# A change to a kernel

A Trainium2 kernel in Tile for eight cores. Each change is traced through the code before it is run; then its result is given, and at the end why.

## The inputs

From the reference program:

~~~python
kernel_name = 'mk_early_fusion_d1_tok_img1024_r4_cbb99f'
~~~

The reference program's inputs, by name, type and shape, before any split over the cores:

~~~text
x: bfloat16 [8, 3, 128, 128]
txt: bfloat16 [8, 128, 256]
L0_tok_ln1_g: bfloat16 [768]
L0_tok_ln1_b: bfloat16 [768]
L0_tok_W: bfloat16 [768, 256]
L0_tok_b: bfloat16 [256]
L0_tok_ln2_g: bfloat16 [256]
L0_tok_ln2_b: bfloat16 [256]
L0_attn_norm_g: bfloat16 [256]
L0_attn_norm_b: bfloat16 [256]
L0_attn_Wq: bfloat16 [256, 1024]
L0_attn_Wkv: bfloat16 [256, 2048]
L0_attn_q_scale: bfloat16 [64]
L0_attn_k_scale: bfloat16 [64]
L0_attn_null_kv: bfloat16 [16, 4, 64]
L0_attn_Wout: bfloat16 [1024, 256]
L0_ffn_W_up: bfloat16 [1024, 256]
L0_ffn_W_down: bfloat16 [256, 1024]
L0_ffn_W_q: bfloat16 [512, 256]
L0_ffn_keys: bfloat16 [4, 64, 2, 64]
L0_ffn_down_embed: bfloat16 [1024, 256]
L0_ffn_up_embed: bfloat16 [1024, 256]
~~~

## The kernel

This version passes the check below. Parts that the changes do not touch are left out, as marked.

~~~python
import math
import concourse.bass as bass
import concourse.tile as tile
from concourse import mybir
from concourse.replica_groups import get_cc_xor_peer_info
F32 = mybir.dt.float32
BF = mybir.dt.bfloat16
AF = mybir.ActivationFunctionType
OP = mybir.AluOpType
AX = mybir.AxisListType
PSUM = bass.MemoryType.PSUM
EPS = 1e-5
LN2 = math.log(2.0)
def input_shard_spec():
    s = ("core_a", "core_b", "hbm")
    return {"x": (s, None, None, None), "txt": (s, None, None)}
def kernel(tc, ins, outs):
    nc = tc.nc
    PE, V, A, G, SP = nc.tensor, nc.vector, nc.scalar, nc.gpsimd, nc.sync
    out = outs[0]
    with tc.tile_pool(name="cp", bufs=1) as cp:
        ps_cm = tc.tile_pool(name="ps", bufs=1, space=PSUM)
        pp = ps_cm.__enter__()
        def sb(shape, dt, name):
            return cp.tile(shape, dt, name=name)
        def s1(dt=F32):
            return pp.tile([128, 512 if dt == F32 else 1024], dt, name="s1", tag="s1", bufs=2)
        def d2(dt=F32):
            return pp.tile([128, 2, 512 if dt == F32 else 1024], dt, name="d2", tag="d2", bufs=3)
        def mm(o, l, r, start, stop, **kw):
            return PE.matmul(o, lhsT=l, rhs=r, start=start, stop=stop, **kw)
# ... lines 32 to 43 left out
        A.dma_start(out=txt[:], in_=ins["txt"][0])
        A.dma_start(out=stage2[0:2, :], in_=ins["L0_attn_norm_g"].rearrange("(k p) -> k p", p=128))
        A.dma_start(out=stage2[2:4, :], in_=ins["L0_attn_norm_b"].rearrange("(k p) -> k p", p=128))
# ... lines 47 to 85 left out
        ue = sb([128, 8, 256], BF, "ue")
# ... lines 87 to 92 left out
        G.affine_select(out=b16v, in_=b16v, pattern=[[-16, 8], [0, 16]], compare_op=OP.is_ge, fill=0.0, base=0, channel_multiplier=1)
        G.affine_select(out=b16v, in_=b16v, pattern=[[16, 8], [0, 16]], compare_op=OP.is_ge, fill=0.0, base=15, channel_multiplier=-1)
        ident = sb([128, 128], BF, "ident")
        V.memset(ident[:], 1.0)
        G.affine_select(out=ident[:], in_=ident[:], pattern=[[-1, 128]], compare_op=OP.is_equal, fill=0.0, base=0, channel_multiplier=1)
# ... lines 98 to 110 left out
        V.tensor_scalar(out=lb[:, 0:1], in0=hcol[:, 0:1], scalar1=0.5 * LN2, scalar2=8 * LN2 + 3 * LN2 + 0.5 * LN2, op0=OP.mult, op1=OP.add)
# ... lines 112 to 114 left out
        G.affine_select(out=indT[:], in_=indT[:], pattern=[[-2, 8], [-1, 2], [0, 64]], compare_op=OP.is_equal, fill=0.0, base=0, channel_multiplier=1)
# ... lines 116 to 121 left out
        G.tensor_copy(out=dtx[:, 2], in_=dtx[:, 0])
        G.affine_select(out=dtx[:, 0, 66:194], in_=dtx[:, 0, 66:194], pattern=[[-1, 128]], compare_op=OP.is_ge, fill=-1e30, base=0, channel_multiplier=1)
        G.tensor_copy(out=dtx[:, 1], in_=dtx[:, 0])
# ... lines 125 to 148 left out
        G.tensor_copy(out=mrx[:], in_=mrt[:, 0])
# ... lines 150 to 164 left out
        ident2 = sb([128, 64], BF, "ident2")
        G.tensor_copy(out=ident2[0:64], in_=ident[0:64, 0:64])
        G.tensor_copy(out=ident2[64:128], in_=ident[64:128, 64:128])
        xT = sb([128, 2, 194], BF, "xT")
        V.memset(xT[:, :, 64:66], 0.0)
        xnT = sb([128, 2, 192], BF, "xnT")
        def ln_stats(h, n, P, key, two=False):
            st = sb([P, 6], F32, "st" + key)
            V.bn_stats(out=st[:], in_=h)
# ... lines 174 to 185 left out
        def ln_apply(o, h, mv, r):
            V.tensor_scalar(out=o, in0=h, scalar1=mv[:, 0:1], scalar2=r, op0=OP.subtract, op1=OP.mult)
# ... lines 188 to 203 left out
        wupT = sb([128, 2, 1024], BF, "wupT")
        wdT = sb([128, 8, 2, 128], BF, "wdT")
        def bn(h, P, key):
            st = sb([P, 6], F32, "st" + key)
            V.bn_stats(out=st[:], in_=h)
            mv = sb([P, 2], F32, "mv" + key)
            V.bn_aggr(out=mv[:], in_=st[:])
            return mv
        def bn_var(mv, P, key, two):
            vv = sb([P, 2], F32, "vv" + key)
            V.tensor_scalar(out=vv[:, 0:1], in0=mv[:, 1:2], scalar1=1.0, scalar2=EPS, op0=OP.mult, op1=OP.add)
            if two:
                V.tensor_scalar(out=vv[:, 1:2], in0=mv[:, 1:2], scalar1=1.0 + EPS, scalar2=EPS * EPS, op0=OP.mult, op1=OP.add)
            return vv
        def bn_rs(vv, P, key, k):
            lv = sb([P, 2], F32, "lv" + key)
            A.activation(out=lv[:, 0:k], in_=vv[:, 0:k], func=AF.Ln)
            r = sb([P, 2], F32, "r" + key)
            A.activation(out=r[:, 0:k], in_=lv[:, 0:k], func=AF.Exp, scale=-0.5)
            return r
        def norm_apply(h, mv, r, P, key):
            res = []
            for i in range(2):
                o = sb([P, 256], BF, "xx%s%d" % (key, i))
                ln_apply(o[:], h, mv, r[:, i : i + 1])
                res.append(o)
            return res
        def norm_tpose(srcs, P):
            t = s1(BF)
            for i, src in enumerate(srcs):
                for k in range(2):
                    j = 2 * i + k
                    PE.transpose(t[:, j * 128 : j * 128 + P], src[:, k * 128 : k * 128 + 128], ident[0:P, 0:P])
            return t
        def norm_evac(t, P, col, ncol):
            A.copy(out=xT[:, :, col : col + P], in_=t[:, 0:256].rearrange("p (k c) -> p k c", k=2)[:, :, 0:P])
            for k in range(2):
                i = t[:, 256 + k * 128 : 256 + k * 128 + P]
                g, b = vec[:, 32 + k : 33 + k], vec[:, 34 + k : 35 + k]
                if P == 64 and k == 0:
                    V.tensor_scalar(out=xnT[:, k, ncol : ncol + P], in0=i, scalar1=g, scalar2=b, op0=OP.mult, op1=OP.add)
                else:
                    A.activation(out=xnT[:, k, ncol : ncol + P], in_=i, func=AF.Identity, scale=g, bias=b)
        def proj(o, w, src, c, cs):
            for k in range(2):
                mm(o, w[:, k, c * 128 : c * 128 + 128], src[:, k, cs], k == 0, k == 1)
        def rowsums(o, s, cs):
            for c in range(8):
                mm(o, ind[:, 16 - 2 * c : 144 - 2 * c], s[:, c, cs], c == 0, c == 7)
        def rsq(o, ssp, n, key):
            ssb = sb([16, 192], F32, "ssb" + key)
            V.tensor_scalar(out=ssb[:, 0:n], in0=ssp[0:16, 0:n], scalar1=1e-24, scalar2=65536.0, op0=OP.max, op1=OP.mult)
            A.activation(out=ssb[:, 0:n], in_=ssb[:, 0:n], func=AF.Ln)
            for dst, lo, hi, qi in o:
                A.activation(out=dst, in_=ssb[:, lo:hi], func=AF.Exp, scale=-0.5, bias=lb[:, qi : qi + 1])
        def spread(o, rinv, c):
            mm(o, indT[:, c].rearrange("p a b -> p (a b)"), rinv, True, True)
        def hats(hat, raw, t, qi):
            V.scalar_tensor_tensor(out=hat, in0=t, scalar=vec[:, qi : qi + 1], in1=raw, op0=OP.mult, op1=OP.mult)
        def vproj(stream, half):
            P, c0, dst = (128, 66, vtxt) if stream == "x" else (64, 0, vimg)
            t = s1()
            for k in range(2):
                mm(t[0:P, :], xT[:, k, c0 : c0 + P], wkv[:, k, 1024 + half * 512 : 1536 + half * 512], k == 0, k == 1)
            return lambda: A.copy(out=dst[0:P, half * 8 : half * 8 + 8, 0:64], in_=t[0:P, :].rearrange("p (h d) -> p h d", h=8))
        def u_rows(dst, src, k):
            return (lambda j: src[:, j, k * 128 : k * 128 + 128]), (lambda q: dst[:, k, q * 512 : q * 512 + 512])
        def u_down(i):
            return (
                (lambda j: wdn[:, j % 2, (i * 4 + j // 2) * 128 : (i * 4 + j // 2) * 128 + 128]),
                (lambda q: wdT[:, i * 4 + q * 2 : i * 4 + q * 2 + 2].rearrange("p a k d -> p (a k d)")))
        def u_query():
            return (
                (lambda j: wqf[:, j % 4, (j // 4) * 128 : (j // 4) * 128 + 128]),
                (lambda q: wqT[:, q].rearrange("q (h p n) -> q p h n", h=4, p=2)))
        def wpair(*units):
            t = d2(BF)
            for i, u in enumerate(units):
                for j in range(8):
                    PE.transpose(t[:, i, j * 128 : j * 128 + 128], u[0](j), ident[:])
            def evac(copy, *n):
                for k in n:
                    o = units[k // 2][1](k % 2)
                    i = t[:, k // 2, (k % 2) * 512 : (k % 2) * 512 + 512]
                    if len(o.shape) == 4:
                        i = i.rearrange("q (p h n) -> q p h n", h=4, p=2)
                    copy(out=o, in_=i)
            return evac
        ENG = mybir.EngineType
# ... lines 293 to 299 left out
        def warm(n):
            for i in range(n):
                mm(wu[:, 0, 0:256], ident[:], txt[:], True, True)
        warm(3)
        A.activation(out=xsq[:], in_=xn[:], func=AF.Square)
        V.tensor_reduce(out=sst[:, 0], in_=xn[:].rearrange("p c (w q) -> p w c q", q=16), axis=AX.XY, op=OP.add)
        V.tensor_reduce(out=sst[:, 1], in_=xsq[:].rearrange("p c (w q) -> p w c q", q=16), axis=AX.XY, op=OP.add)
# ... lines 307 to 311 left out
        V.tensor_tensor(out=var[:], in0=m2[:, 0], in1=m2[:, 0], op=OP.mult)
        V.scalar_tensor_tensor(out=var[:], in0=m2[:, 1], scalar=EPS, in1=var[:], op0=OP.add, op1=OP.subtract)
        V.tensor_scalar_max(var[:], var[:], EPS)
        rs1 = sb([128, 8], F32, "rs1")
        A.activation(out=rs1[:], in_=var[:], func=AF.Ln)
        A.activation(out=rs1[:], in_=rs1[:], func=AF.Exp, scale=-0.5)
# ... lines 318 to 320 left out
        V.scalar_tensor_tensor(out=nmr[:], in0=m2[:, 0], scalar=-1.0, in1=rs1[:], op0=OP.mult, op1=OP.mult)
# ... lines 322 to 334 left out
        V.tensor_copy(out=vec[:, 32:64], in_=sm[:, 0:32])
        V.tensor_copy(out=gb[:], in_=sm[:, 32:64])
        tp = s1(BF)
        for w in range(4):
            PE.transpose(tp[:, w * 128 : w * 128 + 128], xr[:, 2 * w : 2 * w + 2].rearrange("p a b -> p (a b)"), ident[:])
        xx = norm_apply(txt[:], mvx, rx, 128, "x")
        xg = sb([128, 8, 4, 16], BF, "xg")
        for w in range(4):
            V.tensor_tensor(
                out=xg[:, :, w],
                in0=tp[:, w * 128 : w * 128 + 128].rearrange("p (h f) -> p h f", h=8),
                in1=gb[:, 16:32].unsqueeze(1).to_broadcast([128, 8, 16]), op=OP.mult,
            )
        xgv = xg[:].rearrange("p h w f -> p (h w) f")
        V.tensor_tensor(out=xgv, in0=xgv, in1=gb[:, 0:16].unsqueeze(1).to_broadcast([128, 32, 16]), op=OP.add)
        norm_evac(norm_tpose(xx, 128), 128, 66, 64)
        warm(4)
        kx = d2()
        for c in range(8):
            proj(kx[:, c // 4, (c % 4) * 128 : (c % 4) * 128 + 128], wkv, xT, c, slice(66, 194))
        for b in range(2):
            A.copy(out=kraw[:, b * 4 : b * 4 + 4, 66:194], in_=kx[:, b].rearrange("p (c n) -> p c n", c=4))
            kr = kraw[:, b * 4 : b * 4 + 4, 66:194]
            V.tensor_tensor(out=sk[:, b * 4 : b * 4 + 4, 66:194], in0=kr, in1=kr, op=OP.mult)
        yp = wu[:, 1]
        for f in range(16):
            for par in range(2):
                K = 49 if f == 0 else 48
                mm(yp[par * 32 : par * 32 + 32, 0:256], xgv[par * 64 : par * 64 + K, :, f], wt[par * 64 : par * 64 + K, f], f == 0, f == 15)
        nk = s1()
        for c in range(8):
            mm(nk[:, c * 2 : c * 2 + 2], nullk[:, c * 128 : c * 128 + 128], ident[0:2, 0:2], True, True)
        A.copy(out=kraw[:, :, 64:66], in_=nk[:, 0:16].rearrange("p (c n) -> p c n", c=8))
        V.tensor_tensor(out=sk[:, :, 64:66], in0=kraw[:, :, 64:66], in1=kraw[:, :, 64:66], op=OP.mult)
        eq = wpair(u_query())
        eq(A.copy, 0, 1)
        qx = d2()
        for c in range(8):
            proj(qx[:, c // 4, (c % 4) * 128 : (c % 4) * 128 + 128], wq, xnT, c, slice(64, 192))
        ssk = s1()
        rowsums(ssk[:, 0:130], sk, slice(64, 194))
        y = yp[0:64, 0:256]
        mvt = bn(y, 64, "t2")
        vvt = bn_var(mvt, 64, "t2", False)
        rt = bn_rs(vvt, 64, "t2", 1)
        himg = sb([64, 256], F32, "himg")
        V.scalar_tensor_tensor(out=himg[:], in0=y, scalar=mvt[:, 0:1], in1=g2b[:, 0], op0=OP.subtract, op1=OP.mult)
        def qcopy(b):
            A.copy(out=qraw[:, b * 4 : b * 4 + 4, 64:192], in_=qx[:, b].rearrange("p (c n) -> p c n", c=4))
        def qsquare(b):
            qr = qraw[:, b * 4 : b * 4 + 4, 64:192]
            V.tensor_tensor(out=sq[:, b * 4 : b * 4 + 4, 64:192], in0=qr, in1=qr, op=OP.mult)
        qcopy(0)
        V.scalar_tensor_tensor(out=himg[:], in0=himg[:], scalar=rt[:, 0:1], in1=g2b[:, 1], op0=OP.mult, op1=OP.add)
        rsq([(rinvx[0:16, 1, 0:130], 0, 130, 1)], ssk, 130, "kx")
        mvi = bn(himg[:], 64, "ai")
        vvi = bn_var(mvi, 64, "ai", True)
        ri = bn_rs(vvi, 64, "ai", 2)
        km = s1(BF)
        PE.transpose(km[:, 256:288], stage3[:], ident[0:32, 0:32])
        for i in range(2):
            PE.transpose(km[:, i * 128 : i * 128 + 128], keys[:, i], ident[:])
        warm(8)
        hk = d2()
        for c in range(8):
            spread(hk[:, c // 4, (c % 4) * 128 : (c % 4) * 128 + 128], rinvx[:, 1, 2:130], c)
        V.tensor_copy(out=vec[:, 0:32], in_=km[:, 256:288])
        qsquare(0)
        qcopy(1)
        A.copy(out=kT[:].rearrange("p h k -> p (h k)"), in_=km[:, 0:256])
        xi = [sb([64, 256], BF, "xi%d" % i) for i in range(2)]
        ti = []
        for i in range(2):
            ti.append(s1(BF))
            ln_apply(xi[i][:], himg[:], mvi, ri[:, i : i + 1])
            for k in range(2):
                PE.transpose(ti[i][:, k * 128 : k * 128 + 64], xi[i][:, k * 128 : k * 128 + 128], ident[0:64, 0:64])
            if i == 0:
                A.copy(out=xT[:, :, 0:64], in_=ti[0][:, 0:256].rearrange("p (k c) -> p k c", k=2)[:, :, 0:64])
        for k in range(2):
            V.tensor_scalar(out=xnT[:, k, 0:64], in0=ti[1][:, k * 128 : k * 128 + 64], scalar1=vec[:, 32 + k : 33 + k], scalar2=vec[:, 34 + k : 35 + k], op0=OP.mult, op1=OP.add)
        qsquare(1)
        def khx(b):
            hats(khat[:, b * 4 : b * 4 + 4, 66:194], kraw[:, b * 4 : b * 4 + 4, 66:194], hk[:, b].rearrange("p (c n) -> p c n", c=4), 1)
        kqi = d2()
        for c in range(8):
            proj(kqi[:, 0, c * 64 : c * 64 + 64], wkv, xT, c, slice(0, 64))
        ssq = s1()
        rowsums(ssq[:, 0:128], sq, slice(64, 192))
        ki, qi_ = (kqi[:, i].rearrange("p (c n) -> p c n", c=8) for i in range(2))
        A.activation(out=sk[:, :, 0:64], in_=ki, func=AF.Square)
        for c in range(8):
            proj(kqi[:, 1, c * 64 : c * 64 + 64], wq, xnT, c, slice(0, 64))
        khx(0)
        rsq([(rinvx[0:16, 0, 0:128], 0, 128, 0)], ssq, 128, "qx")
        A.activation(out=sq[:, :, 0:64], in_=qi_, func=AF.Square)
        khx(1)
        ssi = s1()
        rowsums(ssi[:, 0:64], sk, slice(0, 64))
        hq = d2()
        for c in range(8):
            spread(hq[:, c // 4, (c % 4) * 128 : (c % 4) * 128 + 128], rinvx[:, 0, 0:128], c)
        rowsums(ssi[:, 64:128], sq, slice(0, 64))
        A.copy(out=kraw[:, :, 0:64], in_=ki)
        nh = s1()
        for c in range(8):
            spread(nh[:, c * 2 : c * 2 + 2], rinvx[:, 1, 0:2], c)
        hats(khat[:, :, 64:66], kraw[:, :, 64:66], nh[:, 0:16].rearrange("p (c n) -> p c n", c=8), 1)
        rsq([(rinvi[0:16, 1], 0, 64, 1), (rinvi[0:16, 0], 64, 128, 0)], ssi, 128, "i")
        def qhx(b):
            hats(qhat[:, b * 4 : b * 4 + 4, 64:192], qraw[:, b * 4 : b * 4 + 4, 64:192], hq[:, b].rearrange("p (c n) -> p c n", c=4), 0)
        qhx(0)
        qhx(1)
        A.copy(out=qraw[:, :, 0:64], in_=qi_)
        vx = [vproj("x", i) for i in range(2)]
        hi_ = d2()
        for i in (1, 0):
            for c in range(8):
                spread(hi_[:, 1 - i, c * 64 : c * 64 + 64], rinvi[:, i], c)
        for b in range(2):
            cs = slice(b * 4, b * 4 + 4)
            hats(khat[:, cs, 0:64], kraw[:, cs, 0:64], hi_[:, 0, b * 256 : b * 256 + 256].rearrange("p (c n) -> p c n", c=4), 1)
            hats(qhat[:, cs, 0:64], qraw[:, cs, 0:64], hi_[:, 1, b * 256 : b * 256 + 256].rearrange("p (c n) -> p c n", c=4), 0)
        vx[0]()
        vx[1]()
        G.memset(kbd[:], 0.0)
        G.tensor_copy(out=kbd[0:64, :, 0:64], in_=kT[0:64])
        G.tensor_copy(out=kbd[64:128, :, 64:128], in_=kT[64:128])
        for h in range(4):
            G.tensor_copy(out=kc[0:64, h], in_=kT[0:64, h, 0:16].unsqueeze(2).to_broadcast([64, 16, 64]))
            G.tensor_copy(out=kc[64:128, h], in_=kT[64:128, h].unsqueeze(1).to_broadcast([64, 16, 64]))
        G.memset(evx[:], 0.0)
        G.memset(evi[:], 0.0)
        pim = sb([66, 16, 192], BF, "pim")
        ptx = sb([128, 16, 128], BF, "ptx")
        oT = sb([128, 8, 192], BF, "oT")
        kw = dict(skip_group_check=True)
        mTs = {}
        def att_max(g):
            t = d2()
            for b in range(2):
                mm(t[:, b, 0:388].rearrange("p (c n) -> p c n", c=2), ident[:], dtx[:, 0:2], True, False, **kw)
                mm(t[:, b, 388:454], ident[:], dim[:], False, False, **kw)
            for c2 in range(2):
                for b in range(2):
                    c = g * 2 + c2
                    rr = slice(b * 64, b * 64 + 64)
                    mm(t[:, b, c2 * 194 : c2 * 194 + 194], qhat[rr, c, 64:192], khat[rr, c, :], False, False, **kw)
            for c2 in range(2):
                for b in range(2):
                    c = g * 2 + c2
                    rr = slice(b * 64, b * 64 + 64)
                    mm(t[rr, c2, 388:454], qhat[rr, c, 0:64], khat[rr, c, 0:66], False, True, **kw)
            mi = cp.tile([128, 2], F32, name="mi", bufs=2)
            V.tensor_reduce(out=mi[:], in_=t[:, :, 388:454], axis=AX.X, op=OP.max, negate=True)
            V.tensor_reduce(
                out=mpt[g][:].rearrange("p (b c) -> p b c", b=2)[:, :, g * 2 : g * 2 + 2],
                in_=t[:, :, 0:388].rearrange("p b (c n) -> p b c n", c=2), axis=AX.X, op=OP.max, negate=True)
            V.tensor_tensor(
                out=mpi[g][:].rearrange("p (b c) -> p b c", b=2)[:, :, g * 2 : g * 2 + 2],
                in0=mi[:].unsqueeze(1).to_broadcast([128, 2, 2]), in1=hm[:].unsqueeze(2).to_broadcast([128, 2, 2]), op=OP.mult)
        def att_mt(g):
            t = s1()
            mm(t[:, 0:64], mpi[g][:], ident2[:], True, False, **kw)
            mm(t[:, 64:192], mpt[g][:], ident[:], False, True, **kw)
            mT = cp.tile([128, 192], BF, name="mT", bufs=2)
            V.tensor_copy(out=mT[:], in_=t[:, 0:192])
            mTs[g] = mT
        def att_exp(g):
            mT = mTs[g]
            for c2 in range(2):
                c = g * 2 + c2
                t = d2()
                for b in range(2):
                    rr = slice(b * 64, b * 64 + 64)
                    mm(t[0:66, b, 0:192], khat[rr, c, 0:66], qhat[rr, c, :], True, False, **kw)
                    mm(t[0:66, b, 0:192], sel[rr, c, 0:66], mT[rr, :], False, False, **kw)
                    mm(t[0:66, b, 0:64], mlt[rr, 2, 0:66], mrt[rr, 1], False, True, **kw)
                    mm(t[:, b, 192:320], khat[rr, c, 66:194], qhat[rr, c, 64:192], True, False, **kw)
                    mm(t[:, b, 192:320], sel[rr, c, 66:194], mT[rr, 64:192], False, False, **kw)
                    mm(t[:, b, 192:256], mlt[rr, 0], mrx[rr, :], False, False, **kw)
                    mm(t[:, b, 256:320], mlt[rr, 1], mrt[rr, 0], False, True, **kw)
                for b in range(2):
                    h = 2 * c + b
                    sl = 2.0 ** (-(h + 1) / 2)
                    A.activation(out=pim[:, h], in_=t[0:66, b, 0:192], func=AF.Exp, scale=sl)
                    A.activation(out=ptx[:, h], in_=t[:, b, 192:320], func=AF.Exp, scale=sl)
        osx = [sb([128, 4, 64], BF, "osx%d" % i) for i in range(2)]
        osi = [sb([128, 4, 64], BF, "osi%d" % i) for i in range(2)]
        for i in range(2):
            V.memset(osi[i][:], 0.0)
        def att_av(g):
            if g < 3:
                ox, oi = s1(), s1()
            else:
                oo = d2()
                ox, oi = oo[:, 0], oo[:, 1]
            for hh in range(4):
                h = g * 4 + hh
                sl = slice(hh * 65, hh * 65 + 65)
                mm(ox[:, sl], pim[:, h, 64:192], vimg[:, h], True, False)
                mm(ox[:, sl], ptx[:, h], vtxt[:, h], False, True)
                mm(oi[:, sl], pim[:, h, 0:128], vimg[:, h], True, True)
            for o, os_, P in ((ox, osx[g % 2], 128), (oi, osi[g % 2], 64)):
                ov = o[0:P, 0:260].rearrange("p (h d) -> p h d", h=4)
                rz = cp.tile([128, 4], F32, name="rz", bufs=4)
                V.reciprocal(out=rz[0:P], in_=ov[:, :, 64])
                V.tensor_tensor(out=os_[0:P], in0=ov[:, :, 0:64], in1=rz[0:P].unsqueeze(2).to_broadcast([P, 4, 64]), op=OP.mult)
        def att_tt(g):
            tt = s1(BF)
            for i, o in enumerate((osi, osx)):
                for c2 in range(2):
                    j = c2 * 256 + i * 64
                    PE.transpose(tt[:, j : j + 128], o[g % 2][:, 2 * c2 : 2 * c2 + 2].rearrange("p h d -> p (h d)"), ident[:])
            A.copy(out=oT[:, g * 2 : g * 2 + 2], in_=tt[:, 0:512].rearrange("p (c n) -> p c n", c=2)[:, :, 0:192])
        def att_out(g):
            for i, ts in ((0, slice(64, 192)), (1, slice(0, 128))):
                for c in (g * 2, g * 2 + 1):
                    mm(hps[:, i, 0:256], oT[:, c, ts], wout[:, c], c == 0, c == 7)
# ... lines 554 to 569 left out
        att_av(1)
        att_exp(3)
        att_tt(1)
        hps = d2()
        att_out(0)
        att_av(2)
        att_av(3)
        e1 = wpair(u_rows(deT, de, 0), u_rows(deT, de, 1))
        att_tt(2)
        att_out(1)
        att_tt(3)
        e1(V.tensor_copy, 0, 1, 2, 3)
        att_out(2)
        att_out(3)
        e2 = wpair(u_rows(wupT, wup, 0), u_rows(wupT, wup, 1))
        e2(A.copy, 0, 1)
        e3 = wpair(u_down(0), u_down(1))
        wu = s1()
        for i in range(6):
            mm(wu[:, 0:256], ident[:], txt[:], True, True)
        h2x = sb([128, 256], F32, "h2x")
        h2i = sb([64, 256], F32, "h2i")
        x2x = sb([128, 256], BF, "x2x")
        x2i = sb([64, 256], BF, "x2i")
        x2T = sb([128, 2, 256], BF, "x2T")
        V.tensor_tensor(out=h2x[:], in0=hps[:, 0, 0:256], in1=txt[:], op=OP.add)
        mvfx = bn(h2x[:], 128, "fx")
        vvfx = bn_var(mvfx, 128, "fx", False)
        rfx = bn_rs(vvfx, 128, "fx", 1)
        e2(A.copy, 2, 3)
        front.__exit__(None, None, None)
        front = tc.manual_schedule(engines={ENG.PE, ENG.DVE, ENG.Activation, ENG.Pool})
        front.__enter__()
        V.tensor_tensor(out=h2i[:], in0=hps[0:64, 1, 0:256], in1=himg[:], op=OP.add)
        stfi = sb([64, 6], F32, "stfi")
        V.bn_stats(out=stfi[:], in_=h2i[:])
        ln_apply(x2x[:], h2x[:], mvfx, rfx[:, 0:1])
        mvfi = sb([64, 2], F32, "mvfi")
        V.bn_aggr(out=mvfi[:], in_=stfi[:])
        rfi = bn_rs(bn_var(mvfi, 64, "fi", False), 64, "fi", 1)
        t = s1(BF)
        for k in range(2):
            PE.transpose(t[:, k * 128 : k * 128 + 128], x2x[:, k * 128 : k * 128 + 128], ident[:])
        V.tensor_copy(out=x2T[:, :, 128:256], in_=t[:, 0:256].rearrange("p (k c) -> p k c", k=2))
        ln_apply(x2i[:], h2i[:], mvfi, rfi[:, 0:1])
        qT = sb([128, 4, 192], BF, "qT")
        tq = s1()
        for h in range(4):
            for k in range(2):
                mm(tq[:, h * 128 : h * 128 + 128], wqT[:, k, h * 128 : h * 128 + 128], x2T[:, k, 128:256], k == 0, k == 1)
        A.copy(out=qT[:, :, 64:192], in_=tq[:].rearrange("p (c n) -> p c n", c=4))
        t = s1(BF)
        for k in range(2):
            PE.transpose(t[:, k * 128 : k * 128 + 64], x2i[:, k * 128 : k * 128 + 128], ident[0:64, 0:64])
        V.tensor_copy(
            out=x2T[:, :, 0:128].rearrange("p k (a n) -> p k a n", a=2),
            in_=t[:, 0:256].rearrange("p (k c) -> p k c", k=2)[:, :, 0:64].unsqueeze(2).to_broadcast([128, 2, 2, 64]))
        simx = s1()
        for h in range(4):
            mm(simx[:, h * 128 : h * 128 + 128], qT[:, h, 64:192], kbd[:, h], True, True)
        dx = sb([128, 1024], BF, "dx")
        di = sb([128, 1024], BF, "di")
        def dproj(c0):
            t = d2()
            for b in range(2):
                for k in range(2):
                    mm(t[:, b, :], x2T[:, k, c0 : c0 + 128], deT[:, k, b * 512 : b * 512 + 512], k == 0, k == 1)
            return t
        def devac(dst, t):
            for b in range(2):
                A.copy(out=dst[:, b * 512 : b * 512 + 512], in_=t[:, b])
        e3(V.tensor_copy, 0, 1, 2, 3)
        tqi = s1()
        for h in range(4):
            for k in range(2):
                mm(tqi[:, h * 64 : h * 64 + 64], wqT[:, k, h * 128 : h * 128 + 128], x2T[:, k, 0:64], k == 0, k == 1)
        A.copy(out=qT[:, :, 0:64], in_=tqi[:, 0:256].rearrange("p (c n) -> p c n", c=4))
        tdx = dproj(128)
        devac(dx, tdx)
        simi = s1()
        for h in range(4):
            hh, s = h % 2, h // 2
            mm(simi[hh * 64 : hh * 64 + 64, s * 128 : s * 128 + 128], qT[:, h, 0:64], kbd[:, h], True, True)
        def topk_max(sim, nh, key):
            sv = sim[:, 0 : nh * 128].rearrange("p (h c) -> p h c", h=nh)
            x16 = sb([128, nh, 16], F32, "x16" + key)
            ys = sb([128, nh, 16], F32, "ys" + key)
            for h in range(nh):
                V.max(out=x16[:, h, 0:8], in_=sv[:, h, 0:16])
                V.max(out=x16[:, h, 8:16], in_=sv[:, h, 16:64])
                V.max(out=ys[:, h, 0:8], in_=sv[:, h, 64:128])
            return x16, ys
        def topk(x16, ys, nh, key):
            y8, s8 = ys[:, :, 0:8], ys[:, :, 8:16]
            cand = sb([128, nh, 16, 8], F32, "cand" + key)
            V.tensor_tensor(out=cand[:], in0=x16[:].unsqueeze(3).to_broadcast([128, nh, 16, 8]), in1=y8.unsqueeze(2).to_broadcast([128, nh, 16, 8]), op=OP.add)
            for h in range(nh):
                V.max(out=s8[:, h], in_=cand[:, h].rearrange("p a b -> p (a b)"))
            nmx = sb([128, nh], F32, "nmx" + key)
            V.tensor_scalar_mul(nmx[:], s8[:, :, 0], -1.0)
            thr = sb([128, nh], F32, "thr" + key)
            V.tensor_reduce(out=thr[:], in_=ys[:], axis=AX.X, op=OP.max, apply_absolute_value=True)
            V.scalar_tensor_tensor(out=thr[:], in0=thr[:], scalar=-4e-6, in1=s8[:, :, 7], op0=OP.mult, op1=OP.add)
            arg = sb([128, nh, 72], F32, "arg" + key)
            nb = nmx[:].unsqueeze(2)
            eng = G if key == "x" else V
            eng.tensor_tensor(out=arg[:, :, 0:8], in0=s8, in1=nb.to_broadcast([128, nh, 8]), op=OP.add)
            eng.tensor_tensor(out=arg[:, :, 8:72], in0=cand[:, :, 8:16].rearrange("p h a b -> p h (a b)"), in1=nb.to_broadcast([128, nh, 64]), op=OP.add)
            return cand, s8, thr, nmx, arg
        def rest_exp(top, nh, key):
            ex = sb([128, nh, 72], F32, "ex" + key)
            A.activation(out=ex[:], in_=top[4][:], func=AF.Exp)
            return ex
        def denom(ex, nh, key):
            z = sb([128, nh], F32, "z" + key)
            V.tensor_reduce(out=z[:], in_=ex[:, :, 0:8], axis=AX.X, op=OP.add)
            rz = sb([128, nh], F32, "rzf" + key)
            V.reciprocal(out=rz[:], in_=z[:])
            return rz
        def rest(top, ex, rz, d, nh, key):
            cand, s8 = top[0:2]
            rd = sb([128, nh], F32, "rd" + key)
            V.tensor_tensor(out=rd[:], in0=rz[:], in1=d[:, 1023:1024].to_broadcast([128, nh]), op=OP.mult)
            hi = sb([128, nh, 64], F32, "hi" + key)
            V.tensor_tensor(out=hi[:], in0=cand[:, :, 8:16].rearrange("p h a b -> p h (a b)"), in1=s8[:, :, 7:8].to_broadcast([128, nh, 64]), op=OP.is_ge)
            G.tensor_tensor(out=hi[:], in0=hi[:], in1=ex[:, :, 8:72], op=OP.mult)
            G.tensor_tensor(out=hi[:], in0=hi[:], in1=rd[:].unsqueeze(2).to_broadcast([128, nh, 64]), op=OP.mult)
            return hi
        def scores(key, s):
            t = d2()
            for b in range(2):
                if key == "x":
                    mm(t[:, b, :], qT[:, s, 64:192], kc[:, s].rearrange("p x y -> p (x y)")[:, b * 512 : b * 512 + 512], True, True)
                else:
                    for hh in range(2):
                        h = 2 * s + hh
                        mm(t[hh * 64 : hh * 64 + 64, b, :], qT[:, h, 0:64], kc[:, h].rearrange("p x y -> p (x y)")[:, b * 512 : b * 512 + 512], True, True)
            return t
        es, ws = {}, {}
        def expo(t, top, key, s):
            e = sb([128, 1024], BF, "e%s%d" % (key, s))
            A.activation(out=e[:].rearrange("p (b n) -> p b n", b=2), in_=t[:], func=AF.Exp, bias=top[3][:, s : s + 1])
            es[key, s] = e
        def pick(t, top, d, key, s):
            w = sb([128, 1024], BF, "w%s%d" % (key, s))
            V.scalar_tensor_tensor(
                out=w[:].rearrange("p (b n) -> p b n", b=2), in0=t[:], scalar=top[2][:, s : s + 1],
                in1=d[:].rearrange("p (b n) -> p b n", b=2), op0=OP.is_ge, op1=OP.mult)
            ws[key, s] = w
        def mult(key, s, eng):
            eng.tensor_tensor(out=ws[key, s][:], in0=ws[key, s][:], in1=es[key, s][:], op=OP.mult)
        def silu(**k):
            return A.activation(func=AF.Silu, **k)
        act = sb([128, 8, 192], BF, "act")
        def upproj(half):
            t = d2()
            for a4 in range(4):
                a = half * 4 + a4
                o = t[:, a4 // 2, (a4 % 2) * 192 : (a4 % 2) * 192 + 192]
                for k in range(2):
                    mm(o, wupT[:, k, a * 128 : a * 128 + 128], x2T[:, k, 64:256], k == 0, k == 1)
            return t
        def upact(half, t):
            silu(out=act[:, half * 4 : half * 4 + 4].rearrange("p (b c) n -> p b c n", b=2), in_=t[:, :, 0:384].rearrange("p b (c n) -> p b c n", c=2))
        def dense(half):
            for f, cs, P in ((fx, slice(64, 192), 128), (fi, slice(0, 64), 64)):
                for a in range(half * 4, half * 4 + 4):
                    mm(f[0:P, 0:256], act[:, a, cs], wdT[:, a].rearrange("p k d -> p (k d)"), a == 0, False, skip_group_check=True)
        vs = {}
        def hisum(key, hi):
            v = sb([128, 1], F32, "vsum" + key)
            silu(out=hi[:], in_=hi[:], accum_out=v[:])
            vs[key] = v
        def wsilu(key, s, rz):
            w = ws[key, s]
            silu(out=w[:], in_=w[:], scale=rz[:, s : s + 1])
            if s == (3 if key == "x" else 0):
                V.tensor_tensor(out=w[:, 1023:1024], in0=w[:, 1023:1024], in1=vs[key][:], op=OP.add)
        topx = topk(*topk_max(simx, 4, "x"), 4, "x")
        tdi = dproj(0)
        devac(di, tdi)
        sx0 = scores("x", 0)
        sx1 = scores("x", 1)
        expo(sx0, topx, "x", 0)
        xi16, ysi = topk_max(simi, 2, "i")
        mxy = sb([128, 2, 2], F32, "mxy")
        V.tensor_tensor(out=mxy[:, :, 0], in0=xi16[:, :, 0], in1=xi16[:, :, 8], op=OP.max)
        V.tensor_copy(out=mxy[:, :, 1], in_=ysi[:, :, 0])
        exy = sb([128, 2, 2, 64], F32, "exy")
        V.tensor_tensor(
            out=exy[:], in0=simi[:, 0:256].rearrange("p (h a n) -> p h a n", h=2, a=2),
            in1=mxy[:].unsqueeze(3).to_broadcast([128, 2, 2, 64]), op=OP.subtract)
        pick(sx0, topx, dx, "x", 0)
        expo(sx1, topx, "x", 1)
        mult("x", 0, G)
        A.activation(out=exy[:], in_=exy[:], func=AF.Exp)
        sx2 = scores("x", 2)
        topi = topk(xi16, ysi, 2, "i")
        exx = rest_exp(topx, 4, "x")
        expo(sx2, topx, "x", 2)
        for s in range(2):
            e = sb([128, 1024], BF, "ei%d" % s)
            G.tensor_tensor(
                out=e[:].rearrange("p (x y) -> p x y", x=16), in0=exy[:, s, 0, 0:16].unsqueeze(2).to_broadcast([128, 16, 64]),
                in1=exy[:, s, 1].unsqueeze(1).to_broadcast([128, 16, 64]), op=OP.mult)
            es["i", s] = e
        pick(sx1, topx, dx, "x", 1)
        sx3 = scores("x", 3)
        expo(sx3, topx, "x", 3)
        exi = rest_exp(topi, 2, "i")
        rzx = denom(exx, 4, "x")
        pick(sx2, topx, dx, "x", 2)
        up0 = upproj(0)
        mult("x", 1, V)
        hix = rest(topx, exx, rzx, dx, 4, "x")
        pick(sx3, topx, dx, "x", 3)
        up1 = upproj(1)
        mult("x", 2, V)
        si0 = scores("i", 0)
        mult("x", 3, V)
        pick(si0, topi, di, "i", 0)
        si1 = scores("i", 1)
        mult("i", 0, V)
        rzi = denom(exi, 2, "i")
        hii = rest(topi, exi, rzi, di, 2, "i")
        pick(si1, topi, di, "i", 1)
        mult("i", 1, V)
        fx, fi = s1(), s1()
        wsilu("x", 0, rzx)
        upact(0, up0)
        dense(0)
        upact(1, up1)
        dense(1)
        wsilu("x", 1, rzx)
        wpx = d2()
        def wtransx(s):
            for a in range(8):
                mm(wpx[:, a // 4, (a % 4) * 128 : (a % 4) * 128 + 128], ws["x", s][:, a * 128 : a * 128 + 128], ident[:], s == 0 and a % 4 == 0, s == 3, skip_group_check=True)
        wtransx(0)
        wtransx(1)
        hisum("x", hix)
        wsilu("x", 2, rzx)
        wtransx(2)
        wsilu("x", 3, rzx)
        wtransx(3)
        wTx = sb([128, 8, 128], BF, "wTx")
        for b in range(2):
            V.tensor_copy(out=wTx[:, b * 4 : b * 4 + 4].rearrange("p c n -> p (c n)"), in_=wpx[:, b])
        hisum("i", hii)
        wsilu("i", 0, rzi)
        wpi = [d2(), d2()]
        def wtransi(s):
            for a in range(8):
                mm(wpi[a // 4][:, 0, (a % 4) * 64 : (a % 4) * 64 + 64], ws["i", s][:, a * 128 : a * 128 + 128], ident2[:], s == 0 and a % 4 == 0, s == 1, skip_group_check=True)
        wtransi(0)
        wsilu("i", 1, rzi)
        minex = sb([128, 256], BF, "minex")
        minei = sb([64, 256], BF, "minei")
        for a in range(8):
            mm(fx[:, 0:256], wTx[:, a], ue[:, a], False, a == 7, skip_group_check=True)
        V.tensor_tensor(out=minex[:], in0=fx[:, 0:256], in1=h2x[:], op=OP.add)
        wtransi(1)
        wTi = sb([128, 8, 64], BF, "wTi")
        V.tensor_copy(out=wTi[:, 0:4].rearrange("p c n -> p (c n)"), in_=wpi[0][:, 0, 0:256])
        A.copy(out=wTi[:, 4:8].rearrange("p c n -> p (c n)"), in_=wpi[1][:, 0, 0:256])
        for a in range(8):
            mm(fi[0:64, 0:256], wTi[:, a], ue[:, a], False, a == 7, skip_group_check=True)
        V.tensor_tensor(out=minei[:], in0=fi[0:64, 0:256], in1=h2i[:], op=OP.add)
        front.__exit__(None, None, None)
        prio.__exit__(None, None, None)
        ps_cm.__exit__(None, None, None)
        def lanes(mask):
            return bin(mask).count("1")
        with tc.collective(replica_groups=[list(range(8))], shared_outs=[evx[:], evi[:]], sems=2) as cc:
            sx, si = cc.sems
            for arm in tc.SwitchCoreId([mybir.EngineType.Pool], n=128):
                r = arm.logical % 8
                if r:
                    to = get_cc_xor_peer_info(arm.logical, r, node_id_4=arm.node_id_4)
                    kw = dict(pid=to.peer_pid, routing_id=to.peer_routing_id, dma_engine_mask=to.peer_dma_mask)
                    cc.remote_dma(evx[:, r], minex[:], remote_sem=sx, **kw)
                    cc.remote_dma(evi[:, r], minei[:], remote_sem=si, **kw)
                else:
                    cc.wait_entry_barrier(synchronizes=[])
                    n = sum(lanes(get_cc_xor_peer_info(arm.logical ^ q, q, node_id_4=arm.node_id_4).peer_dma_mask) for q in range(1, 8))
                    cc.wait_inc(sx, n, acquire=[evx[:]])
                    cc.wait_inc(si, n, acquire=[evi[:]])
        A.dma_start(out=out[0, 64:192, :], in_=minex[:])
        SP.dma_start(out=out[1:8, 64:192, :].rearrange("r t d -> t r d"), in_=evx[:, 1:8])
        for par in range(2):
            pr = slice(par * 32, par * 32 + 32)
            A.dma_start(out=out[0, 0:64, :].rearrange("(x par) d -> par x d", par=2)[par], in_=minei[pr])
        for par in range(2):
            pr = slice(par * 32, par * 32 + 32)
            (SP, A)[par].dma_start(out=out[1:8, 0:64, :].rearrange("r (x par) d -> par x r d", par=2)[par], in_=evi[pr, 1:8])
~~~

## The check

Each version is built for the chip and then run in the instruction-level simulator with its race detector on. The run must end, and the outputs must be finite and agree with the reference within bounds. A version can fail by a data race, a semaphore race, a deadlock, NaN or inf, wrong values, a read of memory that it has not written, or a refusal by the build. The simulator fills memory that was never written with NaN and refuses most reads of bytes that still belong to an earlier tile. Tile gives a tile its slot at its first write; tiles of one tag take their slots in the order in which the code first writes them, while other ready work may be reordered; a deadlock over slots is found when the kernel is built.

## Change 1, to the kernel above

~~~diff
--- before.py
+++ after.py
@@ -463,6 +463,9 @@
         for h in range(4):
             G.tensor_copy(out=kc[0:64, h], in_=kT[0:64, h, 0:16].unsqueeze(2).to_broadcast([64, 16, 64]))
             G.tensor_copy(out=kc[64:128, h], in_=kT[64:128, h].unsqueeze(1).to_broadcast([64, 16, 64]))
+        vm = {k: sb([128, 128], BF, "vm" + k) for k in "xi"}
+        for k in "xi":
+            G.memset(vm[k][:], 0.0)
         G.memset(evx[:], 0.0)
         G.memset(evi[:], 0.0)
         pim = sb([66, 16, 192], BF, "pim")
@@ -582,7 +585,7 @@
         att_out(2)
         att_out(3)
         e2 = wpair(u_rows(wupT, wup, 0), u_rows(wupT, wup, 1))
-        e2(A.copy, 0, 1)
+        e2(A.copy, 0)
         e3 = wpair(u_down(0), u_down(1))
         wu = s1()
         for i in range(6):
@@ -596,10 +599,11 @@
         mvfx = bn(h2x[:], 128, "fx")
         vvfx = bn_var(mvfx, 128, "fx", False)
         rfx = bn_rs(vvfx, 128, "fx", 1)
-        e2(A.copy, 2, 3)
+        e3(V.tensor_copy, 0, 1)
         front.__exit__(None, None, None)
         front = tc.manual_schedule(engines={ENG.PE, ENG.DVE, ENG.Activation, ENG.Pool})
         front.__enter__()
+        e2(A.copy, 1, 2)
         V.tensor_tensor(out=h2i[:], in0=hps[0:64, 1, 0:256], in1=himg[:], op=OP.add)
         stfi = sb([64, 6], F32, "stfi")
         V.bn_stats(out=stfi[:], in_=h2i[:])
@@ -607,6 +611,7 @@
         mvfi = sb([64, 2], F32, "mvfi")
         V.bn_aggr(out=mvfi[:], in_=stfi[:])
         rfi = bn_rs(bn_var(mvfi, 64, "fi", False), 64, "fi", 1)
+        e2(A.copy, 3)
         t = s1(BF)
         for k in range(2):
             PE.transpose(t[:, k * 128 : k * 128 + 128], x2x[:, k * 128 : k * 128 + 128], ident[:])
@@ -638,14 +643,13 @@
         def devac(dst, t):
             for b in range(2):
                 A.copy(out=dst[:, b * 512 : b * 512 + 512], in_=t[:, b])
-        e3(V.tensor_copy, 0, 1, 2, 3)
+        e3(A.copy, 2, 3)
         tqi = s1()
         for h in range(4):
             for k in range(2):
                 mm(tqi[:, h * 64 : h * 64 + 64], wqT[:, k, h * 128 : h * 128 + 128], x2T[:, k, 0:64], k == 0, k == 1)
         A.copy(out=qT[:, :, 0:64], in_=tqi[:, 0:256].rearrange("p (c n) -> p c n", c=4))
         tdx = dproj(128)
-        devac(dx, tdx)
         simi = s1()
         for h in range(4):
             hh, s = h % 2, h // 2
@@ -670,15 +674,17 @@
             thr = sb([128, nh], F32, "thr" + key)
             V.tensor_reduce(out=thr[:], in_=ys[:], axis=AX.X, op=OP.max, apply_absolute_value=True)
             V.scalar_tensor_tensor(out=thr[:], in0=thr[:], scalar=-4e-6, in1=s8[:, :, 7], op0=OP.mult, op1=OP.add)
+            return cand, s8, thr, nmx
+        def rest_arg(top, nh, key, eng):
+            cand, s8, nmx = top[0], top[1], top[3]
             arg = sb([128, nh, 72], F32, "arg" + key)
             nb = nmx[:].unsqueeze(2)
-            eng = G if key == "x" else V
             eng.tensor_tensor(out=arg[:, :, 0:8], in0=s8, in1=nb.to_broadcast([128, nh, 8]), op=OP.add)
             eng.tensor_tensor(out=arg[:, :, 8:72], in0=cand[:, :, 8:16].rearrange("p h a b -> p h (a b)"), in1=nb.to_broadcast([128, nh, 64]), op=OP.add)
-            return cand, s8, thr, nmx, arg
-        def rest_exp(top, nh, key):
+            return arg
+        def rest_exp(arg, nh, key):
             ex = sb([128, nh, 72], F32, "ex" + key)
-            A.activation(out=ex[:], in_=top[4][:], func=AF.Exp)
+            A.activation(out=ex[:], in_=arg[:], func=AF.Exp)
             return ex
         def denom(ex, nh, key):
             z = sb([128, nh], F32, "z" + key)
@@ -721,36 +727,48 @@
         def silu(**k):
             return A.activation(func=AF.Silu, **k)
         act = sb([128, 8, 192], BF, "act")
-        def upproj(half):
-            t = d2()
-            for a4 in range(4):
-                a = half * 4 + a4
-                o = t[:, a4 // 2, (a4 % 2) * 192 : (a4 % 2) * 192 + 192]
+        def upproj(q):
+            t = s1()
+            for j in range(2):
+                a = q * 2 + j
                 for k in range(2):
-                    mm(o, wupT[:, k, a * 128 : a * 128 + 128], x2T[:, k, 64:256], k == 0, k == 1)
+                    mm(t[:, j * 192 : j * 192 + 192], wupT[:, k, a * 128 : a * 128 + 128], x2T[:, k, 64:256], k == 0, k == 1)
             return t
-        def upact(half, t):
-            silu(out=act[:, half * 4 : half * 4 + 4].rearrange("p (b c) n -> p b c n", b=2), in_=t[:, :, 0:384].rearrange("p b (c n) -> p b c n", c=2))
-        def dense(half):
-            for f, cs, P in ((fx, slice(64, 192), 128), (fi, slice(0, 64), 64)):
-                for a in range(half * 4, half * 4 + 4):
-                    mm(f[0:P, 0:256], act[:, a, cs], wdT[:, a].rearrange("p k d -> p (k d)"), a == 0, False, skip_group_check=True)
-        vs = {}
+        def upact(q, t):
+            silu(out=act[:, q * 2 : q * 2 + 2], in_=t[:, 0:384].rearrange("p (c n) -> p c n", c=2))
+        def dense(f, cs, P):
+            for a in range(8):
+                mm(f[0:P, 0:256], act[:, a, cs], wdT[:, a].rearrange("p k d -> p (k d)"), a == 0, False, skip_group_check=True)
         def hisum(key, hi):
             v = sb([128, 1], F32, "vsum" + key)
             silu(out=hi[:], in_=hi[:], accum_out=v[:])
-            vs[key] = v
-        def wsilu(key, s, rz):
-            w = ws[key, s]
-            silu(out=w[:], in_=w[:], scale=rz[:, s : s + 1])
-            if s == (3 if key == "x" else 0):
-                V.tensor_tensor(out=w[:, 1023:1024], in0=w[:, 1023:1024], in1=vs[key][:], op=OP.add)
-        topx = topk(*topk_max(simx, 4, "x"), 4, "x")
+            G.tensor_copy(out=vm[key][:, 127:128], in_=v[:])
+        def wsilu(key, s, rz, c0=0, c1=1024):
+            w = ws[key, s][:, c0:c1]
+            silu(out=w, in_=w, scale=rz[:, s : s + 1])
+        def outer(key, s, fx16, fy):
+            e = sb([128, 1024], BF, "e%s%d" % (key, s))
+            G.tensor_tensor(
+                out=e[:].rearrange("p (x y) -> p x y", x=16), in0=fx16.unsqueeze(2).to_broadcast([128, 16, 64]),
+                in1=fy.unsqueeze(1).to_broadcast([128, 16, 64]), op=OP.mult)
+            es[key, s] = e
+        xx16, ysx = topk_max(simx, 4, "x")
+        nm3 = sb([128, 2], F32, "nm3")
+        V.tensor_scalar(out=nm3[:, 0:1], in0=xx16[:, 3, 0:1], scalar1=xx16[:, 3, 8:9], scalar2=-1.0, op0=OP.max, op1=OP.mult)
+        V.tensor_scalar_mul(nm3[:, 1:2], ysx[:, 3, 0:1], -1.0)
+        devac(dx, tdx)
+        ex3 = sb([128, 80], F32, "ex3")
+        A.activation(out=ex3[:, 0:16], in_=simx[:, 384:400], func=AF.Exp, bias=nm3[:, 0:1])
+        A.activation(out=ex3[:, 16:80], in_=simx[:, 448:512], func=AF.Exp, bias=nm3[:, 1:2])
+        outer("x", 3, ex3[:, 0:16], ex3[:, 16:80])
         tdi = dproj(0)
         devac(di, tdi)
         sx0 = scores("x", 0)
         sx1 = scores("x", 1)
+        topx = topk(xx16, ysx, 4, "x")
+        argx = rest_arg(topx, 4, "x", G)
         expo(sx0, topx, "x", 0)
+        expo(sx1, topx, "x", 1)
         xi16, ysi = topk_max(simi, 2, "i")
         mxy = sb([128, 2, 2], F32, "mxy")
         V.tensor_tensor(out=mxy[:, :, 0], in0=xi16[:, :, 0], in1=xi16[:, :, 8], op=OP.max)
@@ -759,81 +777,92 @@
         V.tensor_tensor(
             out=exy[:], in0=simi[:, 0:256].rearrange("p (h a n) -> p h a n", h=2, a=2),
             in1=mxy[:].unsqueeze(3).to_broadcast([128, 2, 2, 64]), op=OP.subtract)
+        A.activation(out=exy[:], in_=exy[:], func=AF.Exp)
+        outer("i", 0, exy[:, 0, 0, 0:16], exy[:, 0, 1])
+        sx2 = scores("x", 2)
+        exx = rest_exp(argx, 4, "x")
+        expo(sx2, topx, "x", 2)
+        topi = topk(xi16, ysi, 2, "i")
+        argi = rest_arg(topi, 2, "i", V)
+        exi = rest_exp(argi, 2, "i")
+        up = [upproj(0), upproj(1)]
         pick(sx0, topx, dx, "x", 0)
-        expo(sx1, topx, "x", 1)
+        rzx = denom(exx, 4, "x")
         mult("x", 0, G)
-        A.activation(out=exy[:], in_=exy[:], func=AF.Exp)
-        sx2 = scores("x", 2)
-        topi = topk(xi16, ysi, 2, "i")
-        exx = rest_exp(topx, 4, "x")
-        expo(sx2, topx, "x", 2)
-        for s in range(2):
-            e = sb([128, 1024], BF, "ei%d" % s)
-            G.tensor_tensor(
-                out=e[:].rearrange("p (x y) -> p x y", x=16), in0=exy[:, s, 0, 0:16].unsqueeze(2).to_broadcast([128, 16, 64]),
-                in1=exy[:, s, 1].unsqueeze(1).to_broadcast([128, 16, 64]), op=OP.mult)
-            es["i", s] = e
+        outer("i", 1, exy[:, 1, 0, 0:16], exy[:, 1, 1])
+        sx3 = scores("x", 3)
+        hix = rest(topx, exx, rzx, dx, 4, "x")
+        upact(0, up[0])
+        upact(1, up[1])
         pick(sx1, topx, dx, "x", 1)
-        sx3 = scores("x", 3)
-        expo(sx3, topx, "x", 3)
-        exi = rest_exp(topi, 2, "i")
-        rzx = denom(exx, 4, "x")
+        up = [upproj(2), upproj(3)]
+        si0 = scores("i", 0)
+        mult("x", 1, V)
+        upact(2, up[0])
+        upact(3, up[1])
+        wsilu("x", 1, rzx)
         pick(sx2, topx, dx, "x", 2)
-        up0 = upproj(0)
-        mult("x", 1, V)
-        hix = rest(topx, exx, rzx, dx, 4, "x")
-        pick(sx3, topx, dx, "x", 3)
-        up1 = upproj(1)
         mult("x", 2, V)
-        si0 = scores("i", 0)
-        mult("x", 3, V)
-        pick(si0, topi, di, "i", 0)
-        si1 = scores("i", 1)
-        mult("i", 0, V)
         rzi = denom(exi, 2, "i")
         hii = rest(topi, exi, rzi, di, 2, "i")
-        pick(si1, topi, di, "i", 1)
-        mult("i", 1, V)
+        wpx = d2()
+        def wtransx(s, first=False, last=False):
+            for a in range(8):
+                mm(wpx[:, a // 4, (a % 4) * 128 : (a % 4) * 128 + 128], ws["x", s][:, a * 128 : a * 128 + 128], ident[:], first and a % 4 == 0, last, skip_group_check=True)
+        wtransx(1, first=True)
         fx, fi = s1(), s1()
+        dense(fx, slice(64, 192), 128)
+        dense(fi, slice(0, 64), 64)
         wsilu("x", 0, rzx)
-        upact(0, up0)
-        dense(0)
-        upact(1, up1)
-        dense(1)
-        wsilu("x", 1, rzx)
-        wpx = d2()
-        def wtransx(s):
-            for a in range(8):
-                mm(wpx[:, a // 4, (a % 4) * 128 : (a % 4) * 128 + 128], ws["x", s][:, a * 128 : a * 128 + 128], ident[:], s == 0 and a % 4 == 0, s == 3, skip_group_check=True)
         wtransx(0)
-        wtransx(1)
+        wsilu("x", 2, rzx)
+        pick(sx3, topx, dx, "x", 3)
+        mult("x", 3, V)
+        si1 = scores("i", 1)
+        wtransx(2)
         hisum("x", hix)
-        wsilu("x", 2, rzx)
-        wtransx(2)
+        mm(wpx[:, 1, 384:512], vm["x"][:], ident[:], False, False, skip_group_check=True)
         wsilu("x", 3, rzx)
-        wtransx(3)
-        wTx = sb([128, 8, 128], BF, "wTx")
-        for b in range(2):
-            V.tensor_copy(out=wTx[:, b * 4 : b * 4 + 4].rearrange("p c n -> p (c n)"), in_=wpx[:, b])
+        wtransx(3, last=True)
+        pick(si0, topi, di, "i", 0)
+        mult("i", 0, V)
         hisum("i", hii)
         wsilu("i", 0, rzi)
-        wpi = [d2(), d2()]
-        def wtransi(s):
-            for a in range(8):
-                mm(wpi[a // 4][:, 0, (a % 4) * 64 : (a % 4) * 64 + 64], ws["i", s][:, a * 128 : a * 128 + 128], ident2[:], s == 0 and a % 4 == 0, s == 1, skip_group_check=True)
-        wtransi(0)
-        wsilu("i", 1, rzi)
+        wpi = [d2(), None]
+        def wtransi(s, half):
+            for a in range(half * 4, half * 4 + 4):
+                mm(wpi[half][:, 0, (a % 4) * 64 : (a % 4) * 64 + 64], ws["i", s][:, a * 128 : a * 128 + 128], ident2[:], s == 0 and a % 4 == 0, s == 1, skip_group_check=True)
+            if s == 0 and half == 1:
+                mm(wpi[1][:, 0, 192:256], vm["i"][:], ident2[:], False, False, skip_group_check=True)
+        wTx = sb([128, 8, 128], BF, "wTx")
+        wTi = sb([128, 8, 64], BF, "wTi")
         minex = sb([128, 256], BF, "minex")
         minei = sb([64, 256], BF, "minei")
-        for a in range(8):
-            mm(fx[:, 0:256], wTx[:, a], ue[:, a], False, a == 7, skip_group_check=True)
+        def evac_x(b, copy):
+            copy(out=wTx[:, b * 4 : b * 4 + 4].rearrange("p c n -> p (c n)"), in_=wpx[:, b])
+        def evac_i(b, copy):
+            copy(out=wTi[:, b * 4 : b * 4 + 4].rearrange("p c n -> p (c n)"), in_=wpi[b][:, 0, 0:256])
+        def experts(f, w, P, half):
+            for a in range(half * 4, half * 4 + 4):
+                mm(f[0:P, 0:256], w[:, a], ue[:, a], False, a == 7, skip_group_check=True)
+        wtransi(0, 0)
+        pick(si1, topi, di, "i", 1)
+        wpi[1] = d2()
+        wtransi(0, 1)
+        evac_x(0, A.copy)
+        mult("i", 1, V)
+        experts(fx, wTx, 128, 0)
+        evac_x(1, V.tensor_copy)
+        wsilu("i", 1, rzi, 0, 512)
+        wtransi(1, 0)
+        experts(fx, wTx, 128, 1)
+        wsilu("i", 1, rzi, 512, 1024)
+        evac_i(0, V.tensor_copy)
         V.tensor_tensor(out=minex[:], in0=fx[:, 0:256], in1=h2x[:], op=OP.add)
-        wtransi(1)
-        wTi = sb([128, 8, 64], BF, "wTi")
-        V.tensor_copy(out=wTi[:, 0:4].rearrange("p c n -> p (c n)"), in_=wpi[0][:, 0, 0:256])
-        A.copy(out=wTi[:, 4:8].rearrange("p c n -> p (c n)"), in_=wpi[1][:, 0, 0:256])
-        for a in range(8):
-            mm(fi[0:64, 0:256], wTi[:, a], ue[:, a], False, a == 7, skip_group_check=True)
+        experts(fi, wTi, 64, 0)
+        wtransi(1, 1)
+        evac_i(1, A.copy)
+        experts(fi, wTi, 64, 1)
         V.tensor_tensor(out=minei[:], in0=fi[0:64, 0:256], in1=h2i[:], op=OP.add)
         front.__exit__(None, None, None)
         prio.__exit__(None, None, None)
~~~

### Trace

Step 1, the hunks in order.
- Two SBUF tiles `vm["x"]`, `vm["i"]` [128,128] BF are added and zeroed on Pool.
- `e2` and `e3` evacuations are split and moved between ACT and DVE (tag `d2`); `devac(dx, tdx)` moves below the top-k maxima.
- `topk` loses `arg`; `rest_arg` and `rest_exp(arg, ...)` take it over.
- `upproj` becomes four one-bank `s1` tiles instead of two `d2` tiles; `upact` and `dense` are re-cut.
- `hisum` writes `vm[key][:, 127:128]`, and a matmul adds it in place of the DVE add on column 1023.
- `outer` is new. It builds `es[key, s]` from factors, for x head 3 and for i. New tiles are `nm3` [128,2], `ex3` [128,80] and `e%s%d`.
- The tail reorders picks, mults, `wsilu`, `wtransx`, `wtransi` and the expert matmuls, with `wpi[1]` taken later.

Step 2, early `d2` slots. The order is hps, oo, e1, e2, e3, tdx. Does tdx get a slot? hps is last read by `V.tensor_tensor(out=h2i[:], ...)`, which precedes the PE work of `dproj(128)`, so a slot frees. `e2(A.copy, 3)` comes before the ACT copy of tq and needs only PE transposes already issued. The splits 0 / 1,2 / 3 and 0,1 / 2,3 cover all four quarters. Closed.

Step 3, late `d2` slots, three of them. tdx a, tdi b, sx0 c; sx1 takes a after `devac(dx, tdx)`, and sx2 takes b after `devac(di, tdi)`. sx3 takes c after `pick(sx0...)` and `expo(sx0...)`. si0 takes a after `pick(sx1...)`, wpx b after `pick(sx2...)`, si1 c after `pick(sx3...)`, wpi[0] a after `pick(si0...)`, wpi[1] c after `pick(si1...)`. In each case the releasing `devac` or pick is written before the first write that needs the slot, and its inputs come from earlier work. No cycle here.

Step 4, `s1` slots, two of them. simx p, tqi q, simi q. Upproj 0 needs p: simx is last read by the two `ex3` activations. Upproj 1 needs q: simi is last read by the `exy` subtract. Upproj 2 and 3 follow `upact(0)` and `upact(1)`; fx and fi follow `upact(2)` and `upact(3)`. All those readers are written earlier, so this closes provided the `ex3` activations can run.

Step 5, accumulation bits. By the Trainium skill's PSUM page, a start clears a whole bank's bits over the quadrants written. In `wtransx(1, first=True)` the starts fall on a = 0 (bank 0) and a = 4 (bank 1), and the other chunks find clear bits and overwrite. wtransx 0, 2 and 3 add. In upproj the second start comes only after group j = 0 is complete. `dense(fx...)` starts at a = 0, and the experts continue with no start. Sound.

Step 6, the vm matmul. With `vm["x"]` as lhsT and `ident` as rhs, output row 127 receives v[n], in `wpx[:, 1, 384:512]`, which is chunk a = 7, expert 1023. For i, `ident2` folds the two 64-partition halves into columns 192:256 of `wpi[1]`, after that bank's a = 7 write. The remaining columns of vm are zero from `G.memset(vm[k][:], 0.0)`. Values agree up to one bf16 rounding.

Step 7, head 3 factors. `scores("x", 3)` uses x keys 0:16 and y keys 0:64 of head 3. In simx these are columns 384:400 and 448:512, as the activations read. `nm3` holds minus max(xx16[3,0], xx16[3,8]) and minus ysx[3,0]; their sum is the old `nmx`. Both `ysx` and `xx16` entries are written in `topk_max`. The product of exponentials equals the old `expo`. Right arithmetic.

Step 8, names of the new tiles. Which slots do they take? `sb` is `return cp.tile(shape, dt, name=name)` in the pool `cp` with `bufs=1` and no tag. The name therefore serves as the tag: without that, every `sb` tile would sit in one shared slot, and `name="mi", bufs=2`, `name="mT", bufs=2` and `name="rz", bufs=4`, each made repeatedly, show tiles rotating by name.
- `nm3` is used once. `vmx` and `vmi` are distinct, and so are `argx` and `argi`.
- `ex3 = sb([128, 80], F32, "ex3")` carries name `ex3`.
- In `outer`, `e = sb([128, 1024], BF, "e%s%d" % (key, s))` with key "x" and s = 3 gives `ex3` as well.
The earlier code made `ex3` only once, as the exponent tile of head 3 from `expo`. Now two tiles hold that name, with one slot sized to the larger (2048 bytes).

Step 9, does the slot change hands in time? The first tile gets the slot at `A.activation(out=ex3[:, 0:16], ...)`. It is read by `outer("x", 3, ex3[:, 0:16], ex3[:, 16:80])`, whose only instruction is
`G.tensor_tensor(out=e[:].rearrange(...), in0=fx16..., in1=fy..., op=OP.mult)`.
That instruction reads the old `ex3` through `fx16` and `fy`, and is also the first write of the new `ex3`. The old tile is released only after all its accessors, this instruction among them. The new tile needs the released slot before this instruction can issue. The instruction waits on itself. With `bufs=1` no second slot exists, and no order of the other engines changes this.

Step 10, the other `outer` calls. Keys `ei0` and `ei1` read `exy`, a different name, and each is made once; `expo` with s = 0..2 makes `ex0` to `ex2`. `exx` and `exi` are separate. Only head 3 collides.

Step 11, remaining items. The memory growth is small. Every `outer` operand is in SBUF, so Pool may read it; the `ex3` activations' reads of simx are on ACT, which may read PSUM. In `evac_x`, `evac_i` and `experts` each half is evacuated before its matmuls. `wsilu("i", 1, ...)` in halves covers 0:512 and 512:1024, each written ahead of the matching `wtransi(1, half)`. The left-out lines do not bear on the finding.

Step 12, weighing. Slots, accumulation and arithmetic hold as far as printed. The name collision on `ex3` is a self-dependence over a single slot, present on every schedule, and it is met while the kernel is built. The forecast is a slot deadlock found at the build. The residual doubt is whether the default tag really follows the name given, which the `mi`, `mT` and `rz` tiles strongly indicate.

Verdict before the run: it deadlocks (chance of passing: 5 in 100).

### Result

The version deadlocked.

~~~text
concourse.bass_interp.DeadlockException: Deadlock detected!
Tile ex3_1242 (needed by I-1243, InstTensorTensor from kernel.py::751) is waiting for a slot of tag 'ex3' (without tag= or offset=, a tile's tag is its name) of pool 'cp' (bufs=1); all of that tag's slots are held by ex3_1239.
Tile s1_1344 (needed by I-1345, InstMatmult from kernel.py::31) is waiting for a slot of tag 's1' (without tag= or offset=, a tile's tag is its name) of pool 'ps' (bufs=2); all of that tag's slots are held by s1_1312, s1_1317.
If the tiles on a line above must be live at the same time, raise bufs= for their tag or give some of them another tag.
Core 0, ins I-1269, InstTensorTensor from kernel.py::682 deadlocked waiting for instruction I-1243, InstTensorTensor from kernel.py::751 to start in instruction I-1269
Core 0, ins I-1270, InstTensorTensor from kernel.py::683 deadlocked waiting for instruction I-1269, InstTensorTensor from kernel.py::682 to start in instruction I-1270
Core 0, ins I-1290, InstTensorTensor from kernel.py::751 deadlocked waiting for instruction I-1270, InstTensorTensor from kernel.py::683 to start in instruction I-1290
Core 0, ins I-1295, InstActivation from kernel.py::687 deadlocked waiting for instruction I-1269, InstTensorTensor from kernel.py::682 to complete in instruction I-1295
Core 0, ins I-1295, InstActivation from kernel.py::687 deadlocked waiting for instruction I-1270, InstTensorTensor from kernel.py::683 to complete in instruction I-1295
Core 0, ins I-1297, InstActivation from kernel.py::717 deadlocked waiting for instruction I-1295, InstActivation from kernel.py::687 to start in instruction I-1297
Core 0, ins I-1311, InstActivation from kernel.py::687 deadlocked waiting for instruction I-1297, InstActivation from kernel.py::717 to start in instruction I-1311
Core 0, ins I-1325, InstTensorReduce from kernel.py::691 deadlocked waiting for instruction I-1295, InstActivation from kernel.py::687 to complete in instruction I-1325
[cut]
~~~

## Why change 1 failed

Another version passed the same check. Against the failing version:

~~~diff
--- before.py
+++ after.py
@@ -757,7 +757,7 @@
         V.tensor_scalar(out=nm3[:, 0:1], in0=xx16[:, 3, 0:1], scalar1=xx16[:, 3, 8:9], scalar2=-1.0, op0=OP.max, op1=OP.mult)
         V.tensor_scalar_mul(nm3[:, 1:2], ysx[:, 3, 0:1], -1.0)
         devac(dx, tdx)
-        ex3 = sb([128, 80], F32, "ex3")
+        ex3 = sb([128, 80], F32, "e3f")
         A.activation(out=ex3[:, 0:16], in_=simx[:, 384:400], func=AF.Exp, bias=nm3[:, 0:1])
         A.activation(out=ex3[:, 16:80], in_=simx[:, 448:512], func=AF.Exp, bias=nm3[:, 1:2])
         outer("x", 3, ex3[:, 0:16], ex3[:, 16:80])
~~~

Two tiles share one slot. `ex3 = sb([128, 80], F32, "ex3")` takes tag `ex3` from its name, and `outer("x", 3, ...)` makes `e = sb([128, 1024], BF, "e%s%d" % (key, s))`, which is also named `ex3`. The rule, that a tile without `tag=` or `offset=` is tagged by its name, comes from the message; `bufs=1` for `cp` is in the code.

The two `A.activation` calls write ex3_1239. I-1243, the Pool `tensor_tensor` in `outer`, reads ex3_1239 through `fx16` and `fy`, and it is the first writer of ex3_1242. The slot is released only after I-1243 has read the old tile, yet I-1243 cannot start without the slot, so it waits on itself.

The rest follows. The additions of `rest_arg` for x, I-1269 and I-1270, wait behind I-1243. `rest_exp` for x, I-1295, waits for both, and ACT's I-1297 and I-1311 queue behind it. The second slot line is likely a consequence: s1_1312 and s1_1317 are likely `upproj(0)` and `upproj(1)`, whose `upact` reads sit further down that ACT order.

Before the change only `expo` made an `ex3`, once. The repair renames the factor tile `e3f`, so each tile has its own slot. This cures the fault.

On a chip. The build stops while the instructions are being ordered, so no program exists and nothing reaches a chip.

The trace in hindsight. The forecast was right, and by the real cause. Steps 8 and 9 decided it: equal names, `bufs=1`, one instruction both reading the old tile and first writing the new one.

Step 4 is false where it says "this closes provided the `ex3` activations can run". I-1243, which reads their output, is the one blocked, and the `s1` slots were still stuck. `upproj(2)` also needs `upact(0)`, which stands behind `rest_exp(argx, ...)` and so behind Pool's I-1243.

Step 8's naming rule was an inference from `mi`, `mT` and `rz`; the message confirms it and settles the doubt in step 12. Step 11 sets the left-out lines aside rather than resting on them. The trace named no second fault.

To carry over. When a change adds a tile to a `bufs=1` pool where names serve as tags, expand every formatted name such as `"e%s%d"` for all its arguments and look for an equal literal name. If the tag has a single slot and one instruction reads the older tile and first writes the newer one, it can never start.
